# A change to a kernel

A Trainium2 kernel in raw Bass. Each change is traced through the code before it is run; then its result is given, and at the end why.

## The inputs

From the reference program:

~~~python
kernel_name = 'mk_vit_tower_d1_tok_img2048_r4_05d85d'
~~~

The reference program's inputs, by name, type and shape:

~~~text
x: float32 [32, 64, 64, 2]
L0_tok_A: float32 [64, 64, 64, 2]
L0_tok_B: float32 [64, 64, 2]
L0_tok_log_dt: float32 [64, 1]
L0_attn_wq: float32 [512, 512]
L0_attn_wk: float32 [512, 512]
L0_attn_wv: float32 [512, 512]
L0_attn_wo: float32 [512, 512]
L0_attn_fq1_w: float32 [32, 32]
L0_attn_fq1_b: float32 [32]
L0_attn_fq2_w: float32 [32, 32]
L0_attn_fq2_b: float32 [32]
L0_attn_fk1_w: float32 [32, 32]
L0_attn_fk1_b: float32 [32]
L0_attn_fk2_w: float32 [32, 32]
L0_attn_fk2_b: float32 [32]
L0_attn_norm_w: float32 [32]
L0_ffn_gate_w: float32 [512, 32]
L0_ffn_w_gate: float32 [32, 512, 192]
L0_ffn_w_up: float32 [32, 512, 192]
L0_ffn_w_down: float32 [32, 192, 512]
~~~

## The kernel

This version passes the check below. Parts that the changes do not touch are left out, as marked.

~~~python
import concourse.bass as bass
from concourse import mybir
from contextlib import ExitStack
def s4_attention_moe_tower(
    nc: bass.Bass,
    a_rows: bass.AP,
    a_cols: bass.AP,
    b_col: bass.AP,
    c_col: bass.AP,
    log_dt: bass.AP,
    wq_t: bass.AP,
    wk_t: bass.AP,
    wv_t: bass.AP,
    wo_t: bass.AP,
    feat_t: bass.AP,
    feat_b: bass.AP,
    norm_w: bass.AP,
    gate_w: bass.AP,
    w_in: bass.AP,
    w_down: bass.AP,
    out: bass.AP,
):
# ... lines 23 to 25 left out
    ALU = mybir.AluOpType
    ACT = mybir.ActivationFunctionType
    AX = mybir.AxisListType.X
    ds = bass.ds
    HEADS, NST, CH, L = 64, 64, 32, 512
    T, D = CH * HEADS, L
    KC = D // 128
    DK, NH = 32, 16
    CHUNK = HEADS
    HPC = 128 // DK
    E, TOPK = 32, 8
    CAP = 2 * (T * TOPK // E)
    SUBS, HPS = 4, 4
    HPI = SUBS * HPS
    K_TURNS = HEADS // HPI
    TPG = 4
    GT = TPG * 128
    GROUPS = T // GT
    INTER = 192
    GU = 2 * INTER
    WROW = KC * GU + D
    WSLOT = WROW + D
    WSLOTS = 4
    TPE = CAP // 128
    COLS = E * TPE
    NB = 8
    TILES = -(-(T * TOPK // 128 + E - 1) // NB) * NB
    XROW = D + E
    EPS = 1e-5
    SCALE = float(DK) ** -0.5
    ctx = ExitStack()
    with ctx:
        def sb(name, shape, dt=fp32):
            return ctx.enter_context(nc.sbuf_tensor(name, shape, dt))
        def sem(name):
            return ctx.enter_context(nc.semaphore(name))
        def sems(name, n):
            return [sem(f"{name}{i}") for i in range(n)]
        psum = [ctx.enter_context(nc.psum_tensor(f"bank{i}", [128, 512], fp32)) for i in range(8)]
        h0_dram = nc.dram_tensor("h0_dram", [CH, HEADS, KC, 128], fp32, kind="Internal").ap()
        h0_tok = h0_dram.rearrange("c h b l -> (c h) (b l)")
        x_dram = nc.dram_tensor("x_dram", [T + 128, XROW], fp32, kind="Internal").ap()
        slot_dram = nc.dram_tensor("slot_dram", [128 * COLS, 1], i32, kind="Internal").ap()
# ... lines 69 to 73 left out
        head_mean = sb("head_mean", [128, 128])
        woT = sb("woT", [128, KC, D])
        gwT = sb("gwT", [128, KC, E])
        blk = sb("blk", [128, 4, 128])
        fb = sb("fb", [128, 4])
        fbs = sb("fbs", [128, 1])
# ... lines 80 to 86 left out
        bcol = sb("bcol", [128, HEADS])
        carry = sb("carry", [128, E])
        epsc = sb("epsc", [128, 1])
        spare = sb("spare", [128, 2])
        zrow = sb("zrow", [128, XROW])
        e8 = sb("e8", [128, TPG, E], i32)
        tok = sb("tok", [128, TPG], i32)
# ... lines 94 to 111 left out
        until_i = sb("until_i", [1, E], i32)
        wts_sb = sb("wts_sb", [128, WSLOTS * WSLOT])
        idxc = [sb(f"idxc{i}", [128, 1], u32) for i in range(NB)]
        REGION = 27 * 1024 + 128
        region = sb("region", [128, REGION])
        used = [0]
        def carve(*shape):
            n = 1
            for s in shape:
                n *= s
            a = region[:, used[0]:used[0] + n]
            used[0] += n
            assert used[0] <= REGION, used[0]
            names = "abcd"[:len(shape)]
            if len(shape) == 1:
                return a
            spec = f"p ({' '.join(names)}) -> p {' '.join(names)}"
            return a.rearrange(spec, **{k: v for k, v in zip(names[1:], shape[1:])})
        RX = carve(HPI, 256)
        TY = carve(HPI, 256)
# ... lines 132 to 138 left out
        used[0] = 0
        xn = carve(TPG, D)
        xT = carve(KC, GT)
        qb = carve(KC, GT)
        kb = carve(KC, GT)
        vb = carve(TPG, D)
        at_f1 = used[0]
        f1 = carve(2, GT)
        at_sT = used[0]
        sT = carve(TPG, HPC, KC, CHUNK)
        at_sq = used[0]
        sq = carve(2, GT)
        rt = carve(2, GT)
        end_sq = used[0]
        oT = carve(2, 2, KC, 128)
        end_oT = used[0]
        used[0] = at_f1
        ob = carve(2, GT)
        used[0] = at_sT
        xT2 = carve(KC, GT)
        used[0] = at_sq
        xn2 = carve(TPG, D)
        assert used[0] == end_sq
        used[0] = end_oT
        wqT = carve(KC, D)
        wkT = carve(KC, D)
        wvT = carve(KC, D)
        bst = carve(TPG, 6)
# ... lines 167 to 188 left out
        used[0] = 0
# ... lines 190 to 214 left out
        a_own = sem("a_own")
# ... lines 216 to 218 left out
        a_sq = sem("a_sq")
        a_on = sem("a_on")
# ... lines 221 to 223 left out
        a_xst = sem("a_xst")
# ... lines 225 to 245 left out
        NKR = 7
        Y1 = KR0 + NKR
        FIN = Y1 + 3
        LEVELS = FIN + 1
        SQUARES = [lv for lv in range(Y1) if lv != PL]
        TURNED = range(Y1 - 1)
# ... lines 252 to 256 left out
        def numbered(steps):
            return {step: n + 1 for n, step in enumerate(steps)}
        M_EV = numbered([(kind, lv) for kind, lv, u in k_order if u == 0])
        R_EV = [("x", -1)]
# ... lines 261 to 263 left out
        R_EV = numbered(R_EV + [("x", FIN)])
        T_EV = []
# ... lines 266 to 268 left out
        T_EV = numbered(T_EV + [("y", Y1 + i) for i in range(3)])
        NM_EV, NR_EV, NT_EV = len(M_EV), len(R_EV), len(T_EV)
        C_W2 = 3 * HPC + 2
        T_DVE = 14
        def gathered(t, u):
            return 16 * (t // NB + 1) if isinstance(t, int) else (16 // NB) * (t - u) + 16
        def heads_of(u):
            return range(u * HPS, (u + 1) * HPS)
        def sub(u):
            return slice(u * HPS, (u + 1) * HPS)
        PAIRS = TPG // 2
        last_products = [f"P.{j}" for j in range(1, TPG)]
        experts_in = [f"T2.{k}" for k in range(KC)] + ["LG"]
        def s_units(j):
            return [f"S.{j}.{i}" for i in range(HPC)]
        def attention_units(before):
            units = [f"T1.{k}" for k in range(KC)] + ["Q.0"]
            units += last_products if before else []
            units += ["Q.1", "Q.2", "Q.3", "K.0", "K.1", "K.2"]
            units += experts_in if before else []
            units += ["K.3"]
            for m in range(KC):
                units += [f"FQ1.{m}", f"FQ2.{m}", f"FK1.{m}", f"FK2.{m}"]
            units += ["V.0", "V.1"]
            units += ["POS"] if before else []
            units += ["V.2", "V.3"]
            units += s_units(0) + s_units(1) + s_units(2) + ["O.0.0", "O.0.1"] + s_units(3)
            units += ["N.0.0", "N.0.1", "O.1.0", "O.1.1", "P.0", "N.1.0", "N.1.1"]
            return units
        class Part:
            def __init__(self, units, before, group):
                self.units, self.before, self.group = units, before, group
                self.at, self.uses = {}, [0] * 8
                for n, name in enumerate(units):
                    self.at[name] = (n % 8, self.uses[n % 8])
                    self.uses[n % 8] += 1
            def count(self, name, g):
                b, c = self.at[name]
                return b, (g - self.group) * self.uses[b] + self.before[b] + c
            def after(self, runs):
                return [x + runs * y for x, y in zip(self.before, self.uses)]
        a_first = Part(attention_units(False), [0] * 8, 0)
        a_group = Part(attention_units(True), a_first.after(1), 1)
        a_last = Part(last_products + experts_in + ["POS"], a_group.after(GROUPS - 1), GROUPS)
        @block.sync
        def _(sp):
            sp.dma_start(dtb[:, :], log_dt[0, :].partition_broadcast(128)).then_inc(c_in, 16)
            sp.dma_start(bcol[:, :], b_col).then_inc(c_in, 16)
            def load_expert(e, slot):
                at = slot * WSLOT
                src = w_in[e] if isinstance(e, int) else w_in[ds(e, 1)].rearrange("a p n -> (a p) n")
                low = w_down[e] if isinstance(e, int) else w_down[ds(e, 1)].rearrange("a p n -> (a p) n")
                sp.dma_start(wts_sb[:, at:at + WROW], src).then_inc(f_win, 16)
                sp.dma_start(wts_sb[0:64, at + WROW:at + WSLOT], low).then_inc(f_win, 16)
            def load_turn(t):
                hs = ds(t * HPI, HPI) if not isinstance(t, int) else slice(t * HPI, (t + 1) * HPI)
                sp.dma_start(st_rlo, a_rows[:, hs, :]).then_inc(k_in, 16)
                sp.dma_start(st_rhi[0:64], a_rows[64:128, hs, :]).then_inc(k_in, 16)
                sp.dma_start(st_rhi[64:128], a_rows[0:64, hs, :]).then_inc(k_in, 16)
                sp.dma_start(st_tlo, a_cols[:, hs, :]).then_inc(k_in, 16)
                sp.dma_start(st_thi[0:64], a_cols[64:128, hs, :]).then_inc(k_in, 16)
                sp.dma_start(st_thi[64:128], a_cols[0:64, hs, :]).then_inc(k_in, 16)
                sp.dma_start(st_c, c_col[:, hs, :]).then_inc(k_in, 16)
            def store_turn(t):
                for u in range(SUBS):
                    sp.wait_ge(k_r[u], t * NR_EV + NR_EV)
                hs = ds(t * HPI, HPI) if not isinstance(t, int) else slice(t * HPI, (t + 1) * HPI)
                for b in range(KC):
                    sp.dma_start(h0_dram[:, hs, b, :], k_rows[32 * b:32 * b + 32]).then_inc(k_out, 16)
# ... lines 338 to 343 left out
            for i in range(HPC):
                r = slice(DK * i, DK * (i + 1))
                sp.dma_start(blk[r, :, r], feat_t).then_inc(c_w2, 16)
                sp.dma_start(fb[r, :], feat_b).then_inc(c_w2, 16)
                sp.dma_start(nwc[r, :], norm_w).then_inc(c_w2, 16)
            sp.dma_start(woT[:, :, :], wo_t).then_inc(c_w2, 16)
# ... lines 350 to 393 left out
            def link(ins):
                own[0] += 1
                ins.then_inc(c_poolx, 1)
                pool.wait_ge(c_poolx, own[0])
# ... lines 398 to 405 left out
            def first_t(it):
                pool.wait_ge(k_in, 112 * it + 112)
                for u in range(SUBS):
                    pool.wait_ge(k_mm[u], it * NM_EV + 1)
                    def dts(x, n):
                        return x[:, ds(it * HPI + u * HPS, HPS)].unsqueeze(2).to_broadcast([128, HPS, n])
                    pool.tensor_tensor(TY[:, sub(u), 0:64], st_tlo[:, sub(u), :], dts(hdn, NST), ALU.mult)
                    pool.tensor_tensor(TY[:, sub(u), 64:128], st_thi[:, sub(u), :], dts(hd, NST), ALU.mult)
                    pool.tensor_tensor(TY[:, sub(u), 128:160], st_c[:, sub(u), :], dts(hdn, CH), ALU.mult)\
                        .then_inc(k_ti[u], 1)
# ... lines 416 to 458 left out
            def gather(t, u):
                col = pool.value_load(step_i[1:2, ds(t, 1)], min_val=0, max_val=COLS)
                pool.tensor_copy(idxc[u][:, :], slots[:, ds(col, 1)].bitcast(u32)).then_inc(f_idx, 1)
                pool.wait_ge(f_idx, 1)
                pool.sem_inc(f_idx, -1)
                pool.indirect_dma_start(
                    out=xg[u], out_offset=None, in_=x_dram,
                    in_offset=bass.IndirectOffsetOnAxis(ap=idxc[u][:, 0:1], axis=0)).then_inc(f_xg[u], 16)
            def add_rows(t, u):
                pool.wait_ge(f_ye, t + 3)
                pool.sem_inc(p_seen, 1)
                pool.indirect_dma_start(
                    out=out, out_offset=bass.IndirectOffsetOnAxis(ap=idxc[u][:, 0:1], axis=0),
                    in_=ysb[u % 2], in_offset=None, compute_op=ALU.add).then_inc(f_scat, 16)
            def added(t):
                pool.wait_ge(f_scat, 16 * t + 16)
                pool.sem_inc(f_done, 1)
            for t in range(NB - 1):
                gather(t, t)
            def step(t, u):
                add_rows(t, u)
                if not isinstance(t, int) or t + NB - 1 < TILES:
                    gather(t + NB - 1, (u + NB - 1) % NB)
                added(t)
# ... lines 483 to 488 left out
        def _(pe):
# ... lines 490 to 536 left out
            def attention(part, g):
                def bank(name):
                    b, n = part.count(name, g)
                    pe.wait_ge(a_free[b], n + 1)
                    return psum[b]
                def filled(ins, name):
                    ins.then_inc(a_full[part.at[name][0]], 1)
                def taken(name):
                    b, n = part.count(name, g)
                    pe.wait_ge(a_free[b], n + 2)
                def all_taken(names):
                    for name in {part.at[name][0]: name for name in names}.values():
                        taken(name)
                for name in part.units:
# ... lines 551 to 563 left out
                    elif kind in ("Q", "K"):
                        m = ix[0]
                        wt = wqT if kind == "Q" else wkT
                        for k in range(KC):
                            if kind == "Q" and m == 0:
                                taken(f"T1.{k}")
                            last = pe.matmul(ps[:, :], wt[:, k, m * 128:(m + 1) * 128], xT[:, k, :],
                                             start=(k == 0), stop=(k == KC - 1))
                    elif kind == "V":
                        j = ix[0]
# ... lines 574 to 576 left out
                    elif kind in ("FQ1", "FQ2", "FK1", "FK2"):
                        m = ix[0]
                        src = qb if kind[1] == "Q" else kb
                        if kind[2] == "1":
                            taken(f"{kind[1]}.{m}")
                        f = (0 if kind[1] == "Q" else 2) + int(kind[2]) - 1
                        last = pe.matmul(ps[:, :], blk[:, f, :], src[:, m, :], start=True, stop=True)
                    elif kind == "S":
                        j, i = ix
                        r = slice(DK * i, DK * i + DK)
# ... lines 587 to 593 left out
                                                 kb[r, m, c], qb[r, m, c], start=True, stop=True,
                                                 tile_position=(DK * i, q * CHUNK))
                    elif kind == "O":
                        pair, q = ix
                        rows = slice(q * CHUNK, (q + 1) * CHUNK)
                        for jj in range(2):
                            j = 2 * pair + jj
                            all_taken([f"V.{j}"] + s_units(j))
                            pe.sem_inc(pe_seen, 1)
                            for m in range(KC):
                                c = (jj * KC + m) * CHUNK
                                for i in range(HPC):
                                    h = HPC * m + i
                                    last = pe.matmul(ps[DK * i:DK * (i + 1), c:c + CHUNK],
                                                     vb[rows, j, h * DK:(h + 1) * DK], sT[rows, j, i, m, :],
                                                     start=True, stop=True, tile_position=(q * CHUNK, DK * i))
                    elif kind == "N":
                        n = 2 * ix[0] + ix[1]
                        pe.wait_ge(a_sq, 2 * PAIRS * g + n + 1)
                        last = pe.matmul(ps[:, :], head_mean[:, :], sq[:, ix[1], :], start=True, stop=True)
                    elif kind == "P":
                        j = ix[0]
                        if j == 0:
                            pe.wait_ge(a_on, 2 * PAIRS * g + 2)
                        else:
                            pe.wait_ge(a_on, 2 * PAIRS * (g - 1) + 2 * (j // 2) + 2)
                        for k in range(KC):
                            last = pe.matmul(ps[:, :], oT[:, j // 2, j % 2, k, :], woT[:, k, :],
                                             start=(k == 0), stop=(k == KC - 1))
                    elif kind == "LG":
                        for j in range(TPG):
# ... lines 625 to 642 left out
            pe.wait_ge(t_dve, 1)
            pe.matmul(psum[0][0:E, 0:128], carry[:, :], ones[:, :], start=True, stop=True).then_inc(t_pe, 1)
            pe.wait_ge(t_dve, 3)
            pe.matmul(psum[1][:, 0:2 * E], ntc[:, :], ui[:, :, :].rearrange("p a b -> p (a b)"),
                      start=True, stop=True).then_inc(t_pe, 1)
            pe.wait_ge(t_dve, 10)
            pe.transpose(psum[2][0:2, 0:128], step_t[:, 0, :], ident[:, :])
            pe.transpose(psum[2][0:2, 128:256], step_t[:, 1, :], ident[:, :]).then_inc(t_pe, 1)
            for x in (f_xtf, f_gu, f_htf, f_y):
                pe.sem_inc(x, 2)
            pe.wait_ge(t_dve, T_DVE)
            def turn_inputs(t, u):
                pe.wait_ge(f_xg[u], gathered(t, u))
                pe.wait_ge(f_xt, t + 1)
                ps = psum[u % 2]
                for k in range(KC):
                    last = pe.transpose(ps[:, k * 128:(k + 1) * 128], xg[u][:, k * 128:(k + 1) * 128], ident[:, :])
                last.then_inc(f_xtf, 1)
            def expert_of(t):
                e = pe.value_load(step_i[0:1, ds(t, 1)], min_val=0, max_val=E - 1)
                return e, weights_of(t)
            def weights_of(t):
                return pe.value_load(woff_i[0:1, ds(t, 1)], min_val=0, max_val=(WSLOTS - 1) * WSLOT)
            def gate_up(t, u, e, at):
                pe.wait_ge(f_win, 32 * e + 32)
                pe.wait_ge(f_xt, t + 3)
                pe.wait_ge(f_h, t + 1)
                ps = psum[2 + u % 2]
                for k in range(KC):
                    last = pe.matmul(ps[:, 0:GU], xgT[u % 2][:, k, :], wts_sb[:, ds(at + k * GU, GU)],
                                     start=(k == 0), stop=(k == KC - 1))
                last.then_inc(f_gu, 1)
            def turn_products(t, u):
                pe.wait_ge(f_h, t + 3)
                pe.wait_ge(f_ht, t + 1)
                ps = psum[4 + u % 2]
                pe.transpose(ps[:, 0:128], hg[u % 2][:, 0:128], ident[:, :])
                pe.transpose(ps[0:64, 128:256], hg[u % 2][:, 128:192], ident[:, :]).then_inc(f_htf, 1)
            def down(t, u, at):
                pe.wait_ge(f_ht, t + 3)
                pe.wait_ge(f_ye, t + 1)
                ps = psum[6 + u % 2]
                pe.matmul(ps[:, :], hT[u % 2][:, 0, :], wts_sb[:, ds(at + KC * GU, D)], start=True, stop=False)
                pe.matmul(ps[:, :], hT[u % 2][0:64, 1, :], wts_sb[0:64, ds(at + WROW, D)], start=False, stop=True)\
                    .then_inc(f_y, 1)
# ... lines 688 to 714 left out
        def _(act):
            act.wait_ge(c_in, 32)
            act.activation(hd[:, :], dtb[:, :], ACT.Exp).then_inc(c_exp, 1)
            with act.Fori(0, K_TURNS) as it:
                for n in range(FIN * SUBS + 2):
                    lv, u = (n - 2) // SUBS, (n - 2) % SUBS
                    if n >= 2 and lv in TURNED:
                        beta = psum[2 * u + 1][:, :].rearrange("p (q n) -> p q n", q=HPS)
                        act.wait_ge(k_mm[u], it * NM_EV + M_EV["tr", lv] + 1)
                        act.activation(TY[:, sub(u), 0:128], beta[:, :, :], ACT.Copy).then_inc(k_t[u], 1)
                    lv, u = n // SUBS, n % SUBS
                    if lv in SQUARES:
# ... lines 727 to 729 left out
                    elif Y1 <= lv < FIN:
                        beta = psum[2 * u + 1][:, :].rearrange("p (q n) -> p q n", q=HPS)
                        c = 128 + CH * (lv - Y1 + 1)
                        act.wait_ge(k_mm[u], it * NM_EV + M_EV["mm", lv] + 1)
                        act.activation(TY[:, sub(u), c:c + CH], beta[:, :, 0:CH], ACT.Copy).then_inc(k_t[u], 1)
            def root(x, var, std, n):
                act.wait_ge(var, n)
                act.activation(x, x, ACT.Sqrt, bias=epsc[:, 0:1]).then_inc(std, 1)
            def attention(part, g, has_next):
                def full(name):
                    b, n = part.count(name, g)
                    act.wait_ge(a_full[b], n + 1)
                    return psum[b]
                def taken(name):
                    b, n = part.count(name, g)
                    act.wait_ge(a_free[b], n + 2)
                def free(ins, name):
                    ins.then_inc(a_free[part.at[name][0]], 1)
                for name in part.units:
                    kind, *ix = name.split(".")
                    ix = [int(x) for x in ix]
                    if kind in ("T1", "T2"):
                        if name == "T2.0":
                            root(rstd2, a_var2, a_std2, g)
                        if kind == "T1" or ix[0] % 2 == 0:
                            dst = xT if kind == "T1" else xT2
                            free(act.activation(dst[:, ix[0], :], full(name)[:, :], ACT.Copy), name)
                    elif kind in ("Q", "K", "V"):
                        dst = {"Q": qb, "K": kb, "V": vb}[kind]
                        free(act.activation(dst[:, ix[0], :], full(name)[:, :], ACT.Copy), name)
                        if name == f"K.{KC - 1}" and has_next:
                            root(rstd, a_var, a_std, g + 2)
                    elif kind in ("FQ1", "FK1"):
                        m = ix[0]
                        if m >= 1:
                            taken(f"FQ2.{m - 1}" if kind == "FQ1" else f"FK2.{m - 1}")
                        if kind == "FQ1":
                            last = act.activation(f1[:, 0, :], full(name)[:, :], ACT.Identity, bias=fbs[:, 0:1],
                                                  scale=SCALE)
                        else:
                            last = act.activation(f1[:, 1, :], full(name)[:, :], ACT.Identity, bias=fb[:, 2:3])
                        free(last, name)
                    elif kind == "O":
                        if name == "O.0.0":
                            act.wait_ge(a_xst, 16 * g + 16)
                        if ix[0]:
                            act.wait_ge(a_on, 2 * PAIRS * g + ix[1] + 1)
                        act.activation(sq[:, ix[1], :], full(name)[:, :], ACT.Square).then_inc(a_sq, 1)
                        free(act.activation(ob[:, ix[1], :], psum[part.at[name][0]][:, :], ACT.Copy), name)
                    elif kind == "N":
                        free(act.activation(rt[:, ix[1], :], full(name)[:, :], ACT.Sqrt, bias=epsc[:, 0:1]), name)
                    elif kind == "LG":
                        taken(name)
                        act.activation(ex, lg, ACT.Exp).then_inc(a_ex, 1)
# ... lines 784 to 791 left out
            def inputs_out(t, u):
                act.wait_ge(f_xtf, t + 3)
                act.wait_ge(f_gu, t + 1)
                act.activation(xgT[u % 2], psum[u % 2][:, :].rearrange("p (a b) -> p a b", a=KC), ACT.Copy)\
                    .then_inc(f_xt, 1)
            def silu(t, u):
                act.wait_ge(f_gu, t + 3)
                act.wait_ge(f_h, t + 1)
                act.activation(sg[u % 2], psum[2 + u % 2][:, 0:INTER], ACT.Silu).then_inc(f_sg, 1)
            inputs_out(0, 0)
            with act.Fori(0, TILES // NB - 1) as it:
# ... lines 803 to 810 left out
        def _(dve):
            dve.wait_ge(c_exp, 1)
            dve.wait_ge(c_pool, 1)
            dve.tensor_scalar(hd[:, :], hd[:, :], 0.5, None, ALU.mult).then_inc(c_dve, 1)
            dve.wait_ge(c_dve, 1)
            dve.tensor_scalar(hds[:, :], hd[:, :], sgn[:, 0:1], None, ALU.mult).then_inc(c_dve, 1)
            dve.tensor_scalar(hdn[:, :], hd[:, :], sgn[:, 0:1], -1.0, ALU.mult, ALU.mult).then_inc(c_dve, 1)
            dve.wait_ge(c_dve, 3)
            OWN_K = 2 * SUBS
            with dve.Fori(0, K_TURNS) as it:
                own = [0]
                def link(ins):
                    own[0] += 1
                    ins.then_inc(k_own, 1)
                    dve.wait_ge(k_own, it * OWN_K + own[0])
# ... lines 826 to 828 left out
                    def dts(x, n):
                        return x[:, ds(it * HPI + u * HPS, HPS)].unsqueeze(2).to_broadcast([128, HPS, n])
# ... lines 831 to 838 left out
                for lv in range(LEVELS):
                    if Y1 <= lv < FIN:
                        continue
                    for u in range(SUBS):
                        alpha = psum[2 * u][:, :].rearrange("p (q n) -> p q n", q=HPS)
                        S = sub(u)
# ... lines 845 to 879 left out
            dve.wait_ge(c_w2, 16 * C_W2)
            dve.tensor_scalar(fbs[:, :], fb[:, 0:1], SCALE, None, ALU.mult).then_inc(c_dve, 1)
            for k in range(KC):
                last = dve.tensor_scalar(woT[:, k, :], woT[:, k, :], nwc[:, 0:1], None, ALU.mult)
            last.then_inc(c_dve, 1)
            dve.sem_inc(a_idd, 1)
            def bc(x, n):
                return x.unsqueeze(2).to_broadcast([128, x.shape[1], n])
            def tile_of(g, j):
                if isinstance(g, int):
                    return hid[:, g * TPG + j, :]
                return hid[:, ds(g * TPG + j, 1), :].rearrange("p a d -> p (a d)")
            def attention(part, g, has_next):
                own = [0]
                def link(ins):
                    own[0] += 1
                    ins.then_inc(a_own, 1)
                    dve.wait_ge(a_own, own[0])
                def full(name):
                    b, n = part.count(name, g)
                    dve.wait_ge(a_full[b], n + 1)
                    return psum[b]
                def taken(name):
                    b, n = part.count(name, g)
                    dve.wait_ge(a_free[b], n + 2)
                def free(ins, name):
                    ins.then_inc(a_free[part.at[name][0]], 1)
                def variances(r, var):
                    link(last_stats[0])
                    for j in range(TPG):
                        last = dve.bn_aggr(mv[:, j, :], bst[:, j, :])
                    link(last)
                    dve.tensor_copy(r, mv[:, :, 1:2].rearrange("p a b -> p (a b)")).then_inc(var, 1)
                def normalise(dst, gg, j, r):
                    return dve.tensor_scalar(dst[:, j, :], tile_of(gg, j), mv[:, j, 0:1], r[:, j:j + 1],
                                             ALU.subtract, ALU.mult)
                last_stats = [None]
                def norm_before():
                    for j in range(TPG):
                        last_stats[0] = dve.bn_stats(bst[:, j, :], tile_of(g - 1, j))
                    variances(rstd2, a_var2)
                    dve.wait_ge(a_std2, g)
                    link(dve.reciprocal(rstd2, rstd2))
                    dve.wait_ge(a_xst, 16 * g)
                    dve.memset(spare[:, 0:1], 0.0)
                    for j in range(TPG):
                        last = normalise(xn2, g - 1, j, rstd2)
                    last.then_inc(a_xn2, 1)
                if part is None:
                    dve.wait_ge(a_h, 16)
                    for j in range(TPG):
                        last_stats[0] = dve.bn_stats(bst[:, j, :], tile_of(0, j))
                    variances(rstd, a_var)
                    dve.wait_ge(a_std, 1)
                    link(dve.reciprocal(rstd, rstd))
# ... lines 935 to 940 left out
                for name in part.units:
                    kind, *ix = name.split(".")
                    ix = [int(x) for x in ix]
                    if kind == "T2":
                        if ix[0] % 2:
                            free(dve.tensor_copy(xT2[:, ix[0], :], full(name)[:, :]), name)
                    elif kind == "K" and nxt is not None:
                        if ix[0] == 0:
                            dve.wait_ge(a_h, 16 * g + 32)
                            dve.memset(spare[:, 1:2], 0.0)
                        last_stats[0] = dve.bn_stats(bst[:, ix[0], :], tile_of(nxt, ix[0]))
                        if ix[0] == KC - 1:
                            variances(rstd, a_var)
                    elif kind in ("FQ2", "FK2"):
                        m = ix[0]
                        taken(f"{kind[:2]}1.{m}")
                        dst, x, bias = (qb, 0, 1) if kind == "FQ2" else (kb, 1, 3)
                        free(dve.scalar_tensor_tensor(dst[:, m, :], full(name)[:, :], fb[:, bias:bias + 1], f1[:, x, :],
                                                      ALU.add, ALU.mult), name)
                        if name == "FQ2.0" and nxt is not None:
                            dve.wait_ge(a_std, g + 2)
                            link(dve.reciprocal(rstd, rstd))
                        if kind == "FK2" and nxt is not None:
                            last = normalise(xn, nxt, m, rstd)
                            if m == TPG - 1:
                                last.then_inc(a_xn, 1)
# ... lines 967 to 969 left out
                                               full(name)[:, 0:KC * CHUNK].rearrange("p (a b) -> p a b", a=KC),
                                               mask[:, :].unsqueeze(1).to_broadcast([128, KC, CHUNK]), ALU.mult), name)
                    elif kind == "N":
                        pair, q = ix
                        taken(f"O.{pair}.{q}")
                        taken(name)
                        link(dve.reciprocal(rt[:, q, :], rt[:, q, :]))
                        dve.tensor_tensor(
                            oT[:, pair, :, :, q * CHUNK:(q + 1) * CHUNK],
                            ob[:, q, :].rearrange("p (a b c) -> p a b c", a=2, b=KC),
                            rt[:, q, :].rearrange("p (a b c) -> p a b c", a=2, b=KC), ALU.mult).then_inc(a_on, 1)
                    elif kind == "P":
                        tile = tile_of(g - 1 if ix[0] else g, ix[0])
                        free(dve.tensor_tensor(tile, full(name)[:, :], tile, ALU.add), name)
                        if ix[0] == TPG - 1:
                            taken(name)
                            norm_before()
                    elif kind == "LG":
                        ps = full(name)[:, 0:TPG * E].rearrange("p (a b) -> p a b", b=E)
                        link(dve.tensor_reduce(mx, ps, AX, ALU.max))
# ... lines 990 to 1000 left out
                        link(last)
                        dve.tensor_scalar(sel, pr2, 0.0, None, ALU.is_lt).then_inc(a_sel, 1)
                        dve.wait_ge(a_sel, g)
                        link(dve.tensor_tensor(pm, pr, sel, ALU.mult))
# ... lines 1005 to 1035 left out
            def listed(ins):
                n[0] += 1
                ins.then_inc(t_dve, 1)
                dve.wait_ge(t_dve, n[0])
# ... lines 1040 to 1069 left out
            def results_out(t, u):
                dve.wait_ge(f_y, t + 3)
                dve.wait_ge(f_done, t + 1)
                dve.tensor_copy(ysb[u % 2], psum[6 + u % 2][:, :]).then_inc(f_ye, 1)
            def products_out(t, u):
                dve.wait_ge(f_htf, t + 3)
                dve.wait_ge(f_y, t + 1)
                dve.tensor_copy(hT[u % 2][:, 0, :], psum[4 + u % 2][:, 0:128])
                dve.tensor_copy(hT[u % 2][0:64, 1, :], psum[4 + u % 2][0:64, 128:256]).then_inc(f_ht, 1)
            def products(t, u):
                e = dve.value_load(step_i[0:1, ds(t, 1)], min_val=0, max_val=E - 1)
                dve.wait_ge(f_xg[u], gathered(t, u))
                dve.wait_ge(f_htf, t + 1)
                dve.wait_ge(f_sg, t + 3)
                dve.scalar_tensor_tensor(hg[u % 2], psum[2 + u % 2][:, INTER:GU], xg[u][:, ds(e + D, 1)],
                                         sg[u % 2], ALU.mult, ALU.mult).then_inc(f_h, 1)
            def step(t, u):
                known = isinstance(t, int)
                if not known or 0 <= t - 2:
                    results_out(t - 2, (u - 2) % NB)
                if not known or 0 <= t - 1 < TILES:
                    products_out(t - 1, (u - 1) % NB)
                if not known or t < TILES:
                    products(t, u)
# ... lines 1094 to 1100 left out
_NAMES = ["a_rows", "a_cols", "b_col", "c_col", "log_dt", "wq_t", "wk_t", "wv_t", "wo_t", "feat_t", "feat_b",
          "norm_w", "gate_w", "w_in", "w_down"]
def kernel(**inputs):
# ... lines 1104 to 1108 left out
    A, B, X = x["L0_tok_A"], x["L0_tok_B"], x["x"]
    def chunks(w):
        return w.reshape(4, 128, w.shape[1]).transpose(1, 0, 2)
# ... lines 1112 to 1132 left out
    for name in _NAMES:
        a = np.ascontiguousarray(host[name])
        arrays[f"in_{name}"] = a
        args.append(nc.dram_tensor(f"in_{name}", a.shape, mb.dt.from_np(a.dtype), kind="ExternalInput").ap())
    out = nc.dram_tensor("out_0", [2048 + 128, 512], mb.dt.from_np(np.dtype("float32")), kind="ExternalOutput").ap()
# ... lines 1138 to 1141 left out
~~~

## The check

Each version is built for the chip and then run in the instruction-level simulator with its race detector on. The run must end, and the outputs must be finite and agree with the reference within bounds. A version can fail by a data race, a semaphore race, a deadlock, NaN or inf, wrong values, a read of memory that it has not written, or a refusal by the build. The simulator fills memory that was never written with NaN and refuses most reads of bytes that still belong to an earlier tile.

## Change 1, to the kernel above

~~~diff
--- before.py
+++ after.py
@@ -38,7 +38,7 @@
     SUBS, HPS = 4, 4
     HPI = SUBS * HPS
     K_TURNS = HEADS // HPI
-    TPG = 4
+    TPG = 2
     GT = TPG * 128
     GROUPS = T // GT
     INTER = 192
@@ -112,7 +112,7 @@
         until_i = sb("until_i", [1, E], i32)
         wts_sb = sb("wts_sb", [128, WSLOTS * WSLOT])
         idxc = [sb(f"idxc{i}", [128, 1], u32) for i in range(NB)]
-        REGION = 27 * 1024 + 128
+        REGION = 26 * 1024
         region = sb("region", [128, REGION])
         used = [0]
         def carve(*shape):
@@ -142,24 +142,14 @@
         qb = carve(KC, GT)
         kb = carve(KC, GT)
         vb = carve(TPG, D)
-        at_f1 = used[0]
         f1 = carve(2, GT)
-        at_sT = used[0]
         sT = carve(TPG, HPC, KC, CHUNK)
-        at_sq = used[0]
-        sq = carve(2, GT)
-        rt = carve(2, GT)
-        end_sq = used[0]
-        oT = carve(2, 2, KC, 128)
-        end_oT = used[0]
-        used[0] = at_f1
-        ob = carve(2, GT)
-        used[0] = at_sT
+        sq = carve(2, TPG * KC * CHUNK)
+        rt = carve(2, TPG * KC * CHUNK)
+        ob = carve(2, TPG * KC * CHUNK)
+        oT = carve(TPG, KC, 128)
+        xn2 = carve(TPG, D)
         xT2 = carve(KC, GT)
-        used[0] = at_sq
-        xn2 = carve(TPG, D)
-        assert used[0] == end_sq
-        used[0] = end_oT
         wqT = carve(KC, D)
         wkT = carve(KC, D)
         wvT = carve(KC, D)
@@ -276,24 +266,24 @@
             return range(u * HPS, (u + 1) * HPS)
         def sub(u):
             return slice(u * HPS, (u + 1) * HPS)
-        PAIRS = TPG // 2
-        last_products = [f"P.{j}" for j in range(1, TPG)]
+        norm_o = ["N.0", "N.1"]
+        products_o = [f"P.{j}" for j in range(TPG)]
         experts_in = [f"T2.{k}" for k in range(KC)] + ["LG"]
         def s_units(j):
             return [f"S.{j}.{i}" for i in range(HPC)]
         def attention_units(before):
-            units = [f"T1.{k}" for k in range(KC)] + ["Q.0"]
-            units += last_products if before else []
-            units += ["Q.1", "Q.2", "Q.3", "K.0", "K.1", "K.2"]
+            units = [f"T1.{k}" for k in range(KC)]
+            units += norm_o if before else []
+            units += ["Q.0", "Q.1", "Q.2"]
+            units += products_o if before else []
+            units += ["Q.3", "K.0", "K.1", "K.2"]
             units += experts_in if before else []
             units += ["K.3"]
             for m in range(KC):
                 units += [f"FQ1.{m}", f"FQ2.{m}", f"FK1.{m}", f"FK2.{m}"]
-            units += ["V.0", "V.1"]
+            units += ["V.0"]
             units += ["POS"] if before else []
-            units += ["V.2", "V.3"]
-            units += s_units(0) + s_units(1) + s_units(2) + ["O.0.0", "O.0.1"] + s_units(3)
-            units += ["N.0.0", "N.0.1", "O.1.0", "O.1.1", "P.0", "N.1.0", "N.1.1"]
+            units += ["V.1"] + s_units(0) + s_units(1) + ["O.0", "O.1"]
             return units
         class Part:
             def __init__(self, units, before, group):
@@ -309,7 +299,7 @@
                 return [x + runs * y for x, y in zip(self.before, self.uses)]
         a_first = Part(attention_units(False), [0] * 8, 0)
         a_group = Part(attention_units(True), a_first.after(1), 1)
-        a_last = Part(last_products + experts_in + ["POS"], a_group.after(GROUPS - 1), GROUPS)
+        a_last = Part(norm_o + products_o + experts_in + ["POS"], a_group.after(GROUPS - 1), GROUPS)
         @block.sync
         def _(sp):
             sp.dma_start(dtb[:, :], log_dt[0, :].partition_broadcast(128)).then_inc(c_in, 16)
@@ -567,7 +557,7 @@
                         for k in range(KC):
                             if kind == "Q" and m == 0:
                                 taken(f"T1.{k}")
-                            last = pe.matmul(ps[:, :], wt[:, k, m * 128:(m + 1) * 128], xT[:, k, :],
+                            last = pe.matmul(ps[:, 0:GT], wt[:, k, m * 128:(m + 1) * 128], xT[:, k, :],
                                              start=(k == 0), stop=(k == KC - 1))
                     elif kind == "V":
                         j = ix[0]
@@ -580,7 +570,7 @@
                         if kind[2] == "1":
                             taken(f"{kind[1]}.{m}")
                         f = (0 if kind[1] == "Q" else 2) + int(kind[2]) - 1
-                        last = pe.matmul(ps[:, :], blk[:, f, :], src[:, m, :], start=True, stop=True)
+                        last = pe.matmul(ps[:, 0:GT], blk[:, f, :], src[:, m, :], start=True, stop=True)
                     elif kind == "S":
                         j, i = ix
                         r = slice(DK * i, DK * i + DK)
@@ -594,31 +584,26 @@
                                                  kb[r, m, c], qb[r, m, c], start=True, stop=True,
                                                  tile_position=(DK * i, q * CHUNK))
                     elif kind == "O":
-                        pair, q = ix
+                        q = ix[0]
                         rows = slice(q * CHUNK, (q + 1) * CHUNK)
-                        for jj in range(2):
-                            j = 2 * pair + jj
+                        for j in range(TPG):
                             all_taken([f"V.{j}"] + s_units(j))
                             pe.sem_inc(pe_seen, 1)
                             for m in range(KC):
-                                c = (jj * KC + m) * CHUNK
+                                c = (j * KC + m) * CHUNK
                                 for i in range(HPC):
                                     h = HPC * m + i
                                     last = pe.matmul(ps[DK * i:DK * (i + 1), c:c + CHUNK],
                                                      vb[rows, j, h * DK:(h + 1) * DK], sT[rows, j, i, m, :],
                                                      start=True, stop=True, tile_position=(q * CHUNK, DK * i))
                     elif kind == "N":
-                        n = 2 * ix[0] + ix[1]
-                        pe.wait_ge(a_sq, 2 * PAIRS * g + n + 1)
-                        last = pe.matmul(ps[:, :], head_mean[:, :], sq[:, ix[1], :], start=True, stop=True)
+                        pe.wait_ge(a_sq, 2 * (g - 1) + ix[0] + 1)
+                        last = pe.matmul(ps[:, :], head_mean[:, :], sq[:, ix[0], :], start=True, stop=True)
                     elif kind == "P":
                         j = ix[0]
-                        if j == 0:
-                            pe.wait_ge(a_on, 2 * PAIRS * g + 2)
-                        else:
-                            pe.wait_ge(a_on, 2 * PAIRS * (g - 1) + 2 * (j // 2) + 2)
+                        pe.wait_ge(a_on, 2 * g)
                         for k in range(KC):
-                            last = pe.matmul(ps[:, :], oT[:, j // 2, j % 2, k, :], woT[:, k, :],
+                            last = pe.matmul(ps[:, :], oT[:, j, k, :], woT[:, k, :],
                                              start=(k == 0), stop=(k == KC - 1))
                     elif kind == "LG":
                         for j in range(TPG):
@@ -753,10 +738,11 @@
                             root(rstd2, a_var2, a_std2, g)
                         if kind == "T1" or ix[0] % 2 == 0:
                             dst = xT if kind == "T1" else xT2
-                            free(act.activation(dst[:, ix[0], :], full(name)[:, :], ACT.Copy), name)
+                            free(act.activation(dst[:, ix[0], :], full(name)[:, 0:GT], ACT.Copy), name)
                     elif kind in ("Q", "K", "V"):
                         dst = {"Q": qb, "K": kb, "V": vb}[kind]
-                        free(act.activation(dst[:, ix[0], :], full(name)[:, :], ACT.Copy), name)
+                        n = D if kind == "V" else GT
+                        free(act.activation(dst[:, ix[0], :], full(name)[:, 0:n], ACT.Copy), name)
                         if name == f"K.{KC - 1}" and has_next:
                             root(rstd, a_var, a_std, g + 2)
                     elif kind in ("FQ1", "FK1"):
@@ -764,20 +750,17 @@
                         if m >= 1:
                             taken(f"FQ2.{m - 1}" if kind == "FQ1" else f"FK2.{m - 1}")
                         if kind == "FQ1":
-                            last = act.activation(f1[:, 0, :], full(name)[:, :], ACT.Identity, bias=fbs[:, 0:1],
+                            last = act.activation(f1[:, 0, :], full(name)[:, 0:GT], ACT.Identity, bias=fbs[:, 0:1],
                                                   scale=SCALE)
                         else:
-                            last = act.activation(f1[:, 1, :], full(name)[:, :], ACT.Identity, bias=fb[:, 2:3])
+                            last = act.activation(f1[:, 1, :], full(name)[:, 0:GT], ACT.Identity, bias=fb[:, 2:3])
                         free(last, name)
                     elif kind == "O":
-                        if name == "O.0.0":
-                            act.wait_ge(a_xst, 16 * g + 16)
-                        if ix[0]:
-                            act.wait_ge(a_on, 2 * PAIRS * g + ix[1] + 1)
-                        act.activation(sq[:, ix[1], :], full(name)[:, :], ACT.Square).then_inc(a_sq, 1)
-                        free(act.activation(ob[:, ix[1], :], psum[part.at[name][0]][:, :], ACT.Copy), name)
+                        q = ix[0]
+                        act.activation(sq[:, q, :], full(name)[:, :], ACT.Square).then_inc(a_sq, 1)
+                        free(act.activation(ob[:, q, :], psum[part.at[name][0]][:, :], ACT.Copy), name)
                     elif kind == "N":
-                        free(act.activation(rt[:, ix[1], :], full(name)[:, :], ACT.Sqrt, bias=epsc[:, 0:1]), name)
+                        free(act.activation(rt[:, ix[0], :], full(name)[:, :], ACT.Sqrt, bias=epsc[:, 0:1]), name)
                     elif kind == "LG":
                         taken(name)
                         act.activation(ex, lg, ACT.Exp).then_inc(a_ex, 1)
@@ -943,24 +926,25 @@
                     ix = [int(x) for x in ix]
                     if kind == "T2":
                         if ix[0] % 2:
-                            free(dve.tensor_copy(xT2[:, ix[0], :], full(name)[:, :]), name)
+                            free(dve.tensor_copy(xT2[:, ix[0], :], full(name)[:, 0:GT]), name)
                     elif kind == "K" and nxt is not None:
                         if ix[0] == 0:
                             dve.wait_ge(a_h, 16 * g + 32)
                             dve.memset(spare[:, 1:2], 0.0)
-                        last_stats[0] = dve.bn_stats(bst[:, ix[0], :], tile_of(nxt, ix[0]))
+                        if ix[0] < TPG:
+                            last_stats[0] = dve.bn_stats(bst[:, ix[0], :], tile_of(nxt, ix[0]))
                         if ix[0] == KC - 1:
                             variances(rstd, a_var)
                     elif kind in ("FQ2", "FK2"):
                         m = ix[0]
                         taken(f"{kind[:2]}1.{m}")
                         dst, x, bias = (qb, 0, 1) if kind == "FQ2" else (kb, 1, 3)
-                        free(dve.scalar_tensor_tensor(dst[:, m, :], full(name)[:, :], fb[:, bias:bias + 1], f1[:, x, :],
+                        free(dve.scalar_tensor_tensor(dst[:, m, :], full(name)[:, 0:GT], fb[:, bias:bias + 1], f1[:, x, :],
                                                       ALU.add, ALU.mult), name)
                         if name == "FQ2.0" and nxt is not None:
                             dve.wait_ge(a_std, g + 2)
                             link(dve.reciprocal(rstd, rstd))
-                        if kind == "FK2" and nxt is not None:
+                        if kind == "FK2" and nxt is not None and m < TPG:
                             last = normalise(xn, nxt, m, rstd)
                             if m == TPG - 1:
                                 last.then_inc(a_xn, 1)
@@ -970,16 +954,15 @@
                                                full(name)[:, 0:KC * CHUNK].rearrange("p (a b) -> p a b", a=KC),
                                                mask[:, :].unsqueeze(1).to_broadcast([128, KC, CHUNK]), ALU.mult), name)
                     elif kind == "N":
-                        pair, q = ix
-                        taken(f"O.{pair}.{q}")
+                        q = ix[0]
                         taken(name)
                         link(dve.reciprocal(rt[:, q, :], rt[:, q, :]))
                         dve.tensor_tensor(
-                            oT[:, pair, :, :, q * CHUNK:(q + 1) * CHUNK],
-                            ob[:, q, :].rearrange("p (a b c) -> p a b c", a=2, b=KC),
-                            rt[:, q, :].rearrange("p (a b c) -> p a b c", a=2, b=KC), ALU.mult).then_inc(a_on, 1)
+                            oT[:, :, :, q * CHUNK:(q + 1) * CHUNK],
+                            ob[:, q, :].rearrange("p (a b c) -> p a b c", a=TPG, b=KC),
+                            rt[:, q, :].rearrange("p (a b c) -> p a b c", a=TPG, b=KC), ALU.mult).then_inc(a_on, 1)
                     elif kind == "P":
-                        tile = tile_of(g - 1 if ix[0] else g, ix[0])
+                        tile = tile_of(g - 1, ix[0])
                         free(dve.tensor_tensor(tile, full(name)[:, :], tile, ALU.add), name)
                         if ix[0] == TPG - 1:
                             taken(name)
~~~

### Trace

1. Hunks in order.
- `TPG` goes from 4 to 2, so GT=256, GROUPS=8, and the shapes of xn, xT, qb, kb, vb, f1, sT, bst shrink.
- `REGION` goes to 26*1024 floats.
- The carve drops the aliases; sq, rt, ob, oT, xn2, xT2 each get their own range.
- The unit list moves N and P.0 into the next group's list and drops the pairs. `a_last` gains N and P.0.
- PE: Q/K and FQ/FK outputs are cut to `0:GT`; O loops over both tiles; N waits `a_sq` at `2*(g-1)+ix+1`; P waits `a_on` at `2*g`.
- ACT: reads are cut to GT; the waits on `a_xst` and `a_on` at O are gone.
- DVE: T2 is cut; `bn_stats` at K is guarded by `ix[0] < TPG`; normalise is limited to m < TPG; N loses `taken("O…")`; P uses `tile_of(g - 1, …)`.

2. Space. The floats are xn, xT, qb, kb, vb at 1024 each (5120), f1 512 (5632), sT 2*4*4*64=2048 (7680), sq, rt, ob, oT, xn2, xT2 at 1024 each (13824), and three weights at 2048 each (19968). The limit is 26624. The carves after bst, and those of the other phases, are left out. The old attention layout reached 25600 after the weights, so this phase shrinks by 5632 up to that point.

3. Shapes. O fills columns `(j*KC+m)*CHUNK`, at most (1*4+3)*64+63=511, so the bank is full and `full(name)[:, :]` is 512 wide, matching sq and ob at TPG*KC*CHUNK=512. The oT slice `[:, :, :, q*64:(q+1)*64]` is 128x2x4x64, equal to ob rearranged with a=2, b=4. All matmul outputs stay inside one bank.

4. Does N see written squares? At g=1 N.0 waits a_sq≥1 and N.1 waits ≥2; O.0 and O.1 of group 0 supply exactly 1 and 2. At g=4 the waits are 7 and 8 after four groups of two. In `a_last`, g=8, they are 15 and 16 after eight groups. P at g=1 waits a_on≥2, met by both DVE products of that period, and at g=8 waits 16. The counts close.

5. Does losing `taken("O…")` expose ob? ACT writes ob in O of group g-1, then performs the square root for N of group g. The Trainium skill gives ACT as a strict FIFO. DVE's remaining `taken(name)` waits for the later ACT instruction, and the kernel signals completion of earlier work by a last increment elsewhere (`products_out`). The wait on N therefore covers ob.

6. Can ACT overwrite sq, ob or rt too early? O.q in group g is filled by PE after PE has issued N and P of the same list. P waited `a_on, 2*g`, so DVE has finished reading ob and rt, and ACT's `full(O.q)` follows that. The sq read by N precedes O on PE, whose matmuls complete in program order. For oT, DVE's next write follows its own `full(P.j)`. The removed `a_xst` wait protected sq, which shared bytes with xn2; with separate ranges only DVE's `dve.wait_ge(a_xst, 16 * g)` is needed, and it remains.

7. The `bn_stats` guard. Before the change, K.3 itself issued `bn_stats` and `variances` at once followed with `link(last_stats[0])`. Now `last_stats[0]` is set at K.0 and K.1 only, while `variances(rstd, a_var)` still runs at `ix[0] == KC - 1`, that is K.3. The call `link(last_stats[0])` does `own[0] += 1`, `ins.then_inc(a_own, 1)` on the K.1 instruction, and places the wait at K.3.

8. What lies between K.1 and K.3 on DVE? In `attention_units(True)` the order is K.0, K.1, K.2, then `experts_in` (T2.0 to T2.3, LG), then K.3. LG contains links: `link(dve.tensor_reduce(mx, ps, AX, ALU.max))`, `link(last)`, `link(dve.tensor_tensor(pm, pr, sel, ALU.mult))`, and possibly others in the omitted lines. In `a_first` no LG stands there, so group 0 is unaffected.

9. Run g=1 by hand. Let the count after `norm_before` at P.1 be c, so `own[0]` is c. K.1's `bn_stats` executes and raises a_own to c+1, since its increment was attached while building K.3. Then LG: `tensor_reduce` gets own=c+1 and the following wait is a_own≥c+1. That is already true from `bn_stats`. The tensor_reduce itself will raise a_own only to c+2. Every link in LG is thus satisfied by the increment of the preceding link, one early, until K.3, where own catches up.

10. Does another wait save the readers? After `link(last)`, DVE issues `dve.tensor_scalar(sel, pr2, 0.0, …)`; what `last` writes is in the omitted lines. For mx, the reader is also omitted, but the link exists for it. `tensor_scalar(sel…)` has its own `a_sel` wait, which by DVE order would also cover earlier DVE work, but it comes after the sel instruction reads pr2. The Trainium skill says the Vector engine's DRAIN does not make a same-engine read-after-write safe without a semaphore. So a read following a link in LG, such as of mx, has nothing ordering it.

11. Is it rather a semaphore race? Both increments come from DVE in queue order, so the wait's first satisfier is fixed: it is simply the wrong instruction. The wait lets the dependent read go with its producer unfinished, which is an unordered access to mx or pr2. No deadlock follows: the total of increments equals `own[0]` at K.3, and the waits are only too weak.

12. Remaining places. normalise with m<2 increments a_xn at m=1, once per group. xn is overwritten after `full(FK2.m)`, and PE had read it in T1 earlier. `norm_before` sets and links its own stats at once. P.j adds to `tile_of(g-1, j)` and precedes the statistics at P.1. The stores and the POS work lie in omitted lines.

13. Weighing: the regrouping of buffers and counts closes, but the late link on K.1's `bn_stats` shifts a_own by one through LG in every group with a successor, on every schedule. The forecast is a data race on the LG statistics on DVE, met at group 1; a semaphore-race report or stale wrong values are the lesser alternatives.

Verdict before the run: it fails with a data race (chance of passing: 7 in 100).

### Result

The version failed with a data race.

~~~text
RaceCondition: Single-core race (core 0)
READ(region) without proper synchronization with prior op WRITE(region) which is DVE instruction #686, but this READ is only synchronized with DVE instructions through #685.
Prior Instruction I-5661 : DVE TensorReduce wait:S[a_full3]>=R[DVE_tmp_5611] out=[dt.float32@region_set+19988:[[26624, 128], [1, 2]]] in=[dt.float32@bank3_set:[[512, 128], [32, 2], [1, 32]]] op=AluOpType.max axis=AxisListType.X  update:S[a_own]++1
Current Instruction I-5663 : DVE TensorTensor wait:S[a_own]>=6 out=[dt.float32@region_set+19990:[[26624, 128], [1, 64]]] in=[dt.float32@bank3_set:[[512, 128], [1, 64]], dt.float32@region_set+19988:[[26624, 128], [1, 2], [0, 32]]] op=AluOpType.subtract  update:S[a_free3]++1
~~~

## Trying a fix

Step 9 found this fault. Its c is 5: two N links, three in `norm_before`. K.1's `bn_stats` supplies the sixth `a_own` increment, so I-5663's `a_own>=6` passes before TensorReduce I-5661 (#686, `mx`) completes. The statistics must be linked at K.1, before LG.

~~~diff
--- before.py
+++ after.py
@@ -934,5 +934,5 @@
                         if ix[0] < TPG:
                             last_stats[0] = dve.bn_stats(bst[:, ix[0], :], tile_of(nxt, ix[0]))
-                        if ix[0] == KC - 1:
+                        if ix[0] == TPG - 1:
                             variances(rstd, a_var)
                     elif kind in ("FQ2", "FK2"):
~~~

`variances` now follows the last `bn_stats` at K.1, so each `a_own` increment is attached before its wait is numbered and the LG links count their own producers. The earlier overwrite of `mv` still follows `norm_before` at P.1, and ACT's root at K.3 merely finds `a_var` raised sooner. No space or total changes. The remaining risk is a second fault hidden in the regrouped N, P or POS work, part of which rests on left-out lines. Chance of passing: 82 in 100.

The patched version passed the check.

The patched version passed, so the `a_own` fault is confirmed in the simulator and no second fault showed; it was not run on a chip. The patch cures: each LG link again counts its own producer. The try's reason, that each increment is now "attached before its wait is numbered", is not what changed: `link` numbers and attaches in one call in both versions. What changed is that the instructions that carry the increments again run in the order of their numbers. It gives up having LG between the last `bn_stats` and its wait. "must be linked at K.1" is too strong: K.2 also precedes `experts_in`, so `variances` there would close the gap too.

## Why change 1 failed

A wait numbered by `link` is sure to cover its producer when the instructions that carry the increments run in the order in which `link` numbers them. Here K.1's `bn_stats` ran before the LG instructions and was numbered after them. Before the change TPG equalled KC, so K.3's own `bn_stats` was linked at once. The Trainium skill's VectorE page says that the DRAIN does not make a same-engine read-after-write safe. It reports stale reads of a `[P,1]` statistic taken as a scalar operand; here the maxima are a broadcast tensor operand, so a stale read on a chip is possible but was not shown.

The trace in hindsight. Steps 7 to 9 decided it. Step 13 is false in "in every group with a successor": group 0 has a successor but no LG, as step 8 itself says, so the shift starts at group 1. Steps 8 and 10 rested on left-out lines for the other LG links and for the reader of `mx`; the message settles that reader as the TensorTensor subtract. Step 10's `pr2` pair was never reported, and the patched version passed.

To carry over. When a change can part an instruction from the later call that attaches and numbers its increment, as a shortened loop or a moved unit can, check that no other link on that semaphore falls between the instruction and that call.
